# A change to a kernel

A Trainium2 kernel in raw Bass. Each change is traced through the code before it is run; then its result is given, and at the end why.

## The inputs

From the reference program:

~~~python
kernel_name = 'mk_seq_postln_d1_jaxref_r8_24fc2b'
~~~

The reference program's inputs, by name, type and shape:

~~~text
L0_attn_x: float32 [8, 512, 128]
L0_attn_norm_w: float32 [128]
L0_attn_in_proj_w: float32 [512, 128]
L0_attn_conv_w: float32 [256, 1, 4]
L0_attn_conv_b: float32 [256]
L0_attn_x_proj_w: float32 [96, 256]
L0_attn_dt_proj_w: float32 [256, 64]
L0_attn_dt_proj_b: float32 [256]
L0_attn_A_log: float32 [256, 16]
L0_attn_D: float32 [256]
L0_attn_out_proj_w: float32 [128, 256]
L0_ffn_w_gate: int32 [384, 128]
L0_ffn_w_up: int32 [384, 128]
L0_ffn_w_down: int32 [128, 384]
~~~

## The kernel

This version passes the check below. Parts that the changes do not touch are left out, as marked.

~~~python
import concourse.bass as bass
from concourse import mybir
from contextlib import ExitStack
def mamba_swiglu_postln(nc, x, norm_w, in_w, conv_w, conv_b, xp_w, dt_w, dt_b, a_log, d_skip, out_w,
                        gate_w, up_w, down_w, out):
    f32, f32r, i32 = mybir.dt.float32, mybir.dt.float32r, mybir.dt.int32
    ALU, ACT, AX = mybir.AluOpType, mybir.ActivationFunctionType, mybir.AxisListType
    P = 128
    B, T, M = x.shape
    TILES = T // P
    DI = out_w.shape[1]
    HALVES = DI // P
    NS = a_log.shape[1]
    R = dt_w.shape[1]
    TAPS = conv_w.shape[2]
    NL = 4
    DB = P // NL
    BLOCKS = P // DB
    CHUNKS = NS // NL
    QUADS = HALVES * CHUNKS
    GROUPS = BLOCKS * QUADS
    HID = gate_w.shape[0] // P
    XB = R + NS
    XC = XB + NS
# ... lines 25 to 27 left out
    DECAYS = 3
    ctx = ExitStack()
    with ctx:
# ... lines 31 to 36 left out
        def sem(name):
            return ctx.enter_context(nc.semaphore(name))
        tap_t = sb("tap_t", [M, HALVES, TAPS, P])
        res_t = sb("res_t", [M, HALVES, P])
        xb_t = sb("xb_t", [P, HALVES, XC])
        dt_t = sb("dt_t", [R, HALVES, P])
# ... lines 43 to 47 left out
        nw = sb("nw", [M, 1])
        cw = sb("cw", [P, HALVES, TAPS])
        cb = sb("cb", [P, HALVES])
        dtb = sb("dtb", [P, HALVES])
        dsk = sb("dsk", [P, HALVES])
        a_exp = sb("a_exp", [P, CHUNKS * HALVES * BLOCKS])
        a_neg = sb("a_neg", [P, CHUNKS * HALVES * BLOCKS])
        ident = sb("ident", [P, P])
        pick = sb("pick", [XC, 2 * CHUNKS, P])
        gather = sb("gather", [P, DB])
        powm = sb("powm", [P, B * TILES])
        x_all = sb("x_all", [P, B * TILES, M])
        x_ss = sb("x_ss", [P, B * TILES])
        x_ms = sb("x_ms", [P, B * TILES])
        x_rs = sb("x_rs", [P, B * TILES])
        hx = sb("hx", [P, TILES, M])
        h_t = sb("h_t", [M, TAPS - 1 + T])
        z_abs, z_pos, z_e, z_wm, z_ln = [sb(f"z_{n}", [P, HALVES, T]) for n in ("abs", "pos", "e", "wm", "ln")]
        z_w, delta, du = z_abs, z_ln, z_wm
        xd = pair("xd", [XC, T])
        u = pair("u_", [P, HALVES, T])
        sres = pair("sres", [P, HALVES, T])
        delta_rep = sb("delta_rep", [P, HALVES, BLOCKS, T])
        du_rep = sb("du_rep", [P, HALVES, BLOCKS, T])
        b_rep = pair("b_rep", [P, CHUNKS, T])
        y_out = pair("y_out", [P, TILES, M])
        prod_all = sb("prod", [P, 2, BLOCKS, T])
        prod = [prod_all[:, i, :, :] for i in range(2)]
        state = sb("state", [P, BLOCKS, T])
        weighted = pair("weighted", [P, BLOCKS, T])
        x_sq = prod_all[:, :, :, :].rearrange("p a c f -> p (a c f)")
        def room(buf):
            flat, at = buf.rearrange("p c t -> p (c t)"), [0]
            def cut(rows, cols, dt=f32):
                at[0] += cols
                assert at[0] <= BLOCKS * T
                return flat[0:rows, at[0] - cols:at[0]].bitcast(dt)
            return cut
        cut = room(state[:, :, :])
        in_raw = cut(P, 2 * HALVES * M).rearrange("p (c m) -> p c m", m=M)
        xp_raw, dt_raw = cut(XC, DI), cut(P, HALVES * R).rearrange("p (h r) -> p h r", r=R)
        al_raw, out_raw = cut(HALVES * BLOCKS, DB * NS), cut(M, DI)
        al_q = sb("al_q", [HALVES * BLOCKS, CHUNKS, P])
        cut = room(weighted[0][:, :, :])
        gate_raw, up_raw = [cut(P, HID * M, i32).rearrange("p (b m) -> p b m", m=M) for _ in range(2)]
        down_raw = cut(M, HID * P, i32)
        cut = room(weighted[1][:, :, :])
        gate_f, up_f = [cut(P, HID * M).rearrange("p (b m) -> p b m", m=M) for _ in range(2)]
        down_f = cut(M, HID * P)
        cut = room(delta_rep[:, 0, :, :])
        in_tap = cut(P, HALVES * TAPS * M).rearrange("p (h j m) -> p h j m", h=HALVES, j=TAPS)
        g = sb("g", [P, HALVES, T])
# ... lines 100 to 106 left out
        x1 = sb("x1", [P, TILES, M])
        x1_hi = sb("x1_hi", [M, T], f32r)
        x1_lo = sb("x1_lo", [M, T], f32r)
        g_th = sb("g_th", [P, 2, T])
        g_act = sb("g_act", [P, HID, T])
# ... lines 112 to 118 left out
        decay_ps = [pb(f"decay_ps{i}") for i in range(DECAYS)]
        c_ps = pb("c_ps")
        y_ps = pb("y_ps")
        dense_ps = [pb(f"dense_ps{i}") for i in range(3)]
        ld_x0 = sem("ld_x0")
        ld_x = sem("ld_x")
# ... lines 125 to 130 stand in the diff
        consts0 = sem("consts0")
        ident_ready = sem("ident_ready")
        consts = sem("consts")
        pad_ready = sem("pad_ready")
        in_scaled = sem("in_scaled")
        wt_turned = sem("wt_turned")
        wt_taken = sem("wt_taken")
        ffn_float = sem("ffn_float")
        al_sorted = sem("al_sorted")
        a_exped = sem("a_exped")
        a_ready = sem("a_ready")
        skip_ready = sem("skip_ready")
        ms_step = sem("ms_step")
        ms_ready = sem("ms_ready")
        rs_ready = sem("rs_ready")
        hx_ready = sem("hx_ready")
        full = [sem(f"full{i}") for i in range(3)]
        taken = [sem(f"taken{i}") for i in range(3)]
# ... lines 149 to 159 stand in the diff
        c_ready = sem("c_ready")
        weighted_ready = sem("weighted_ready")
        summed = sem("summed")
        g_ready = sem("g_ready")
        r1_ready = sem("r1_ready")
        ln1_step = sem("ln1_step")
# ... lines 166 to 178 left out
        y_free = [sem(f"y_free{i}") for i in range(2)]
        PLAN = [["C", "S", "h", "xs0", "proj"],
                ["C", "S", "xs1", "res0"],
                ["C", "res1", "S", "xd"],
                ["C", "S", "z0", "z1", "x1"],
                ["C", "S", "gate0", "up0", "gate1", "up1", "gate2"],
# ... lines 185 to 198 stand in the diff
                self.scan = 0 <= k0 < B
                self.ins = k0 < B - 1
                self.outs = k0 > 0
                self.now, self.next = k0 % 2, (k0 + 1) % 2
                self.names = jobs_of(k0)
                earlier = [n for k in range(-1, k0) for n in jobs_of(k)]
                self.before = [sum(BANK[n] == b for n in earlier) for b in range(3)]
            def count(self, each, batch, n):
                return each * (self.k0 + batch) + n + each * self.ahead
            def wait(self, eng, s, each, batch, n):
                if each * (self.k0 + batch) + n > 0:
                    eng.wait_ge(s, self.count(each, batch, n))
            def job_count(self, name, less=0):
                mine = [n for n in self.names if BANK[n] == BANK[name]]
                at = self.before[BANK[name]] + mine.index(name) + 1 - less
                return at, at + sum(b == BANK[name] for b in BANK.values()) * self.ahead
            def wait_full(self, eng, name):
                eng.wait_ge(full[BANK[name]], self.job_count(name)[1])
            def wait_taken(self, eng, name):
                eng.wait_ge(taken[BANK[name]], self.job_count(name)[1])
            def wait_free(self, eng, name):
                at, value = self.job_count(name, 1)
                if at > 0:
                    eng.wait_ge(taken[BANK[name]], value)
            def ps(self, name):
                return dense_ps[BANK[name]]
            def take(self, ins, name):
                ins.then_inc(taken[BANK[name]], 1)
        def run(eng, iteration):
            for k in (-1, 0):
                iteration(Iteration(k))
            with eng.Fori(0, (B - 2) // 2) as i:
                for k in (1, 2):
                    iteration(Iteration(k, 2 * i))
            for k in (B - 1, B):
                iteration(Iteration(k))
        block = ctx.enter_context(nc.Block())
        @block.sync
        def _(sp):
            for s in y_free:
                sp.sem_inc(s, 16)
            xv = x.rearrange("b (i t) m -> t (b i) m", t=P)
            sp.dma_start(x_all[:, 0:TILES, :], xv[:, 0:TILES, :]).then_inc(ld_x0, 16)
            sp.dma_start(xp_raw[:, :], xp_w).then_inc(ld_xp, 16)
            sp.dma_start(dt_raw[:, :, :], dt_w.rearrange("(h d) r -> d h r", h=HALVES)).then_inc(ld_xp, 16)
            sp.dma_start(x_all[:, TILES:, :], xv[:, TILES:, :]).then_inc(ld_x, 16)
            sp.dma_start(gate_raw[:, :, :], gate_w.rearrange("(b h) m -> h b m", h=P)).then_inc(ld_ffn, 16)
# ... lines 246 to 255 stand in the diff
                if it.ins:
                    halves = [value(it.count(HALVES, 1, h + 1)) for h in range(HALVES)]
                if it.outs:
# ... lines 259 to 270 stand in the diff
                    sp.dma_start(rows.rearrange("(i t) m -> t i m", t=P), y_out[it.next][:, :, :]
                                 ).then_inc(y_free[it.next], 16)
            run(sp, iteration)
            for s in y_free:
                sp.wait_ge(s, 16 + 16 * (B // 2))
        @block.tensor
# ... lines 277 to 296 stand in the diff
                e = HALVES * BLOCKS
                for q in range(CHUNKS):
                    turn(y_ps[:, q * e:(q + 1) * e], al_q[:, q, :], ident[0:e, 0:e])
                for h in range(HALVES):
# ... lines 301 to 307 stand in the diff
                        last = turn(ps[:, b * P:(b + 1) * P], w(b), ident[:, :])
                    last.then_inc(wt_turned, 1)
            def spread_c(it, quad):
                it.wait(pe, weighted_ready, QUADS, 0, quad)
                mm(c_ps[:, :], pick[:, CHUNKS + quad % CHUNKS, :], xd[it.now][:, :], start=True, stop=True
                   ).then_inc(c_ready, 1)
            def sum_states(it, quad, batch=0):
                h, q = quad // CHUNKS, quad % CHUNKS
                it.wait(pe, weighted_ready, QUADS, batch, quad + 1)
                if q == 0:
                    it.wait(pe, g_ready, HALVES, batch, h)
                    side = it.now if batch == 0 else it.next
                    mm(y_ps[:, :], skip_t[:, h, :], u[side][:, h, :], start=True, stop=False)
                for c in range(BLOCKS):
                    last = mm(y_ps[DB * c:DB * c + DB, :], gather[:, :], weighted[quad % 2][:, c, :],
                              start=False, stop=(q == CHUNKS - 1), tile_position=(0, DB * c))
                last.then_inc(summed, 1)
            def job(it, name):
                ps, kind, n = it.ps(name), name, 0
                if name != "x1" and name[-1].isdigit():
                    kind, n = name[:-1], int(name[-1])
                it.wait_free(pe, name)
                if kind == "h":
                    it.wait(pe, hx_ready, 1, 1, 1)
                    for i in range(TILES):
                        last = turn(ps[:, i * P:(i + 1) * P], hx[:, i, :], ident[:, :])
                elif kind == "xs":
                    if n == 0:
                        it.wait_taken(pe, "h")
                        if it.k0 == -1:
                            pe.wait_ge(pad_ready, 1)
                    for j in range(TAPS):
                        last = mm(ps[:, :], tap_t[:, n, j, :], h_t[:, j:j + T], start=(j == 0), stop=(j == TAPS - 1))
                elif kind == "res":
                    last = mm(ps[:, :], res_t[:, n, :], h_t[:, TAPS - 1:], start=True, stop=True)
                elif kind == "xd":
                    it.wait_taken(pe, "xs0")
                    it.wait_taken(pe, "xs1")
                    for h in range(HALVES):
                        last = mm(ps[0:XC, :], xb_t[:, h, :], u[it.next][:, h, :],
                                  start=(h == 0), stop=(h == HALVES - 1))
                elif kind == "z":
                    it.wait_taken(pe, "xd")
                    last = mm(ps[:, :], dt_t[:, n, :], xd[it.next][0:R, :], start=True, stop=True)
                elif kind == "b":
                    last = mm(ps[:, :], pick[:, n, :], xd[it.next][:, :], start=True, stop=True)
                elif kind == "proj":
                    it.wait(pe, g_ready, HALVES, -1, HALVES)
                    for i in range(TILES):
                        for h in range(HALVES):
                            last = mm(ps[:, i * P:(i + 1) * P], g[:, h, i * P:(i + 1) * P],
                                      out_t[:, h, :], start=(h == 0), stop=(h == HALVES - 1))
                elif kind == "x1":
                    it.wait(pe, x1_ready, 1, -1, 1)
                    for i in range(TILES):
                        last = turn(ps[:, i * P:(i + 1) * P], x1[:, i, :], ident[:, :])
                elif kind in ("gate", "up"):
                    if name == "gate0":
                        it.wait(pe, x1_hi_ready, 1, -1, 1)
                        it.wait_taken(pe, "x1")
                    w = (gate_t if kind == "gate" else up_t)[:, n, :]
                    mm(ps[:, :], w, x1_hi[:, :], start=True, stop=False)
                    last = mm(ps[:, :], w, x1_lo[:, :], start=False, stop=True)
                elif kind == "down":
                    it.wait_taken(pe, f"up{HID - 1}")
                    for i in range(2):
                        for b in range(HID):
                            last = mm(ps[:, i * P:(i + 1) * P], g_act[:, b, (2 * n + i) * P:(2 * n + i + 1) * P],
                                      down_t[:, b, :], start=(b == 0), stop=(b == HID - 1))
# ... lines 377 to 383 stand in the diff
                    for name in names:
                        if name == "C":
                            if it.scan:
                                spread_c(it, quad)
                        elif name == "S":
                            if quad > 0 and it.scan:
                                sum_states(it, quad - 1)
# ... lines 391 to 408 stand in the diff
            act.dma_start(al_raw[:, :], a_log.rearrange("(b d) n -> b (d n)", d=DB)).then_inc(ld_out, 16)
# ... lines 410 to 420 stand in the diff
                A(decay_ps[n % DECAYS][:, :], delta_rep[:, h, c, :], ACT.Exp, scale=a_neg[:, col:col + 1]
                  ).then_inc(decay_ready, 1)
            def shift_scale(it, mv, mv_ready, ve, nm, ve_ready):
                it.wait(act, mv_ready, 1, -1, 1)
                A(ve[:, :], mv[:, :, 1], ACT.Copy, bias=EPS)
                A(nm[:, :], mv[:, :, 0], ACT.Copy, scale=-1.0).then_inc(ve_ready, 1)
            def normalise(it, dst, r, rs, nmr, shift_ready, ready):
                it.wait(act, shift_ready, 1, -1, 1)
                for i in range(TILES):
                    last = A(dst[:, i, :], r[:, i, :], ACT.Identity, scale=rs[:, i:i + 1], bias=nmr[:, i:i + 1])
                last.then_inc(ready, 1)
            def scale_x(it):
                for i in range(TILES):
                    at = (it.k0 + 1 + it.ahead) * TILES + i
                    xk = x_all[:, at, :] if isinstance(at, int) else x_all[:, bass.ds(at, 1), :]
# ... lines 436 to 488 stand in the diff
                    if step == 12:
                        normalise(it, x1, r1, rs1, nmr1, shift1_ready, x1_ready)
                    if step == 16:
                        it.wait_full(act, "x1")
                        A(x1_hi[:, :], it.ps("x1")[:, :], ACT.Copy).then_inc(x1_hi_ready, 1)
                    for b, at in enumerate((18, 19, 21)):
                        if step == at:
                            it.wait_full(act, f"gate{b}")
                            A(g_th[:, b % 2, :], it.ps(f"gate{b}")[:, :], ACT.Tanh, scale=WSCALE / 2
                              ).then_inc(g_th_ready, 1)
                    if step == 29:
                        shift_scale(it, mv2, mv2_ready, ve2, nm2, ve2_ready)
# ... lines 501 to 518 stand in the diff
            TT = pool.tensor_tensor
            pool.memset(ident[:], 0.0).then_inc(consts0, 1)
            pool.memset(powm[:, :], -0.5).then_inc(consts0, 1)
            pool.memset(gather[:, :], 1.0).then_inc(consts0, 1)
            pool.memset(pick[:, :, :], 0.0).then_inc(consts0, 1)
            sel = pool.affine_select
            pool.wait_ge(consts0, 4)
            sel(out=ident[:, :], in_=ident[:, :], compare_op=ALU.not_equal, fill=1.0, base=0,
                pattern=[[-1, P]], channel_multiplier=1).then_inc(ident_ready, 1)
            sel(out=gather[:, :], in_=gather[:, :], compare_op=ALU.is_ge, fill=0.0, base=0,
                pattern=[[-NL, DB]], channel_multiplier=1).then_inc(consts0, 1)
            sel(out=pick[:], in_=pick[:], compare_op=ALU.not_equal, fill=1.0, base=-R,
                pattern=[[-NL, 2 * CHUNKS], [0, DB], [-1, NL]], channel_multiplier=1).then_inc(consts0, 1)
            pool.wait_ge(consts0, 6)
            sel(out=gather[:, :], in_=gather[:, :], compare_op=ALU.is_ge, fill=0.0, base=NL - 1,
                pattern=[[NL, DB]], channel_multiplier=-1).then_inc(consts, 1)
            pool.wait_ge(ms_ready, 1)
            TT(x_rs[:, 0:TILES], x_ms[:, 0:TILES], powm[:, 0:TILES], ALU.pow).then_inc(rs_ready, 1)
            def late_setup():
                pool.wait_ge(ld_ffn, 48)
                pool.tensor_copy(gate_f[:], gate_raw[:]).then_inc(ffn_float, 1)
                pool.tensor_copy(up_f[:], up_raw[:]).then_inc(ffn_float, 1)
                pool.tensor_copy(down_f[:], down_raw[:]).then_inc(ffn_float, 1)
                pool.wait_ge(ms_ready, 2)
                TT(x_rs[:, TILES:], x_ms[:, TILES:], powm[:, TILES:], ALU.pow).then_inc(rs_ready, 1)
            def multiply(it, quad):
# ... lines 545 to 551 stand in the diff
                    prev.wait_taken(pool, "b3")
                b = b_rep[it.now][:, q, :].unsqueeze(1).broadcast_to([P, BLOCKS, T])
                TT(prod[quad % 2][:, :, :], du_rep[:, h, :, :], b, ALU.mult).then_inc(prod_ready, 1)
            def error(it, h):
                it.wait(pool, wm_ready, 1, 1, 1)
                TT(z_wm[:, h, :], z_e[:, h, :], z_wm[:, h, :], ALU.subtract).then_inc(soft_step, 1)
            def soften(it, h):
                it.wait(pool, ln_ready, 1, 1, 1)
                TT(z_ln[:, h, :], z_ln[:, h, :], z_pos[:, h, :], ALU.add).then_inc(soft_step, 1)
                it.wait(pool, soft_step, 4, 1, 3 + h)
                TT(delta[:, h, :], z_ln[:, h, :], z_wm[:, h, :], ALU.add).then_inc(delta_ready, 1)
            def scale_u(it, h):
                it.wait(pool, delta_ready, HALVES, 1, h + 1)
                if h == HALVES - 1:
                    it.wait(pool, decay_ready, GROUPS, 0, GROUPS)
                TT(du[:, h, :], delta[:, h, :], u[it.next][:, h, :], ALU.mult).then_inc(du_ready, 1)
            def scale_shift(it, ve, nm, ve_ready, rs, nmr, rs_ready_, shift_ready):
                it.wait(pool, ve_ready, 1, -1, 1)
                TT(rs[:, :], ve[:, :], powm[:, 0:TILES], ALU.pow).then_inc(rs_ready_, 1)
                it.wait(pool, rs_ready_, 1, -1, 1)
                TT(nmr[:, :], nm[:, :], rs[:, :], ALU.mult).then_inc(shift_ready, 1)
            def iteration(it):
                if it.k0 == -1:
                    late_setup()
                    return
                for quad in range(1, QUADS):
                    if it.scan:
                        if it.k0 == 0 and quad == 1:
                            pool.wait_ge(prod_ready, 1)
                        multiply(it, quad)
                    if it.outs and quad == 2:
                        scale_shift(it, ve1, nm1, ve1_ready, rs1, nmr1, rs1_ready, shift1_ready)
                    if it.ins and quad == 5:
                        error(it, 0)
                        error(it, 1)
                    if it.ins and quad == 6:
                        soften(it, 0)
                        scale_u(it, 0)
                    if it.ins and quad == 7:
# ... lines 591 to 593 left out
                if it.ins:
                    multiply(Iteration(it.k0 + 1, it.ahead), 0)
# ... lines 596 to 598 left out
        def _(dve):
            TT, TS, STT = dve.tensor_tensor, dve.tensor_scalar, dve.scalar_tensor_tensor
            def mean_square(n, lo, hi):
                flat = x_all[:, lo:hi, :].rearrange("p t m -> p (t m)")
                TT(x_sq[:, lo * M:hi * M], flat, flat, ALU.mult).then_inc(ms_step, 1)
                dve.wait_ge(ms_step, 2 * n - 1)
                dve.tensor_reduce(out=x_ss[:, lo:hi], in_=x_sq[:, lo * M:hi * M].rearrange("p (t m) -> p t m", m=M),
                                  op=ALU.add, axis=AX.X).then_inc(ms_step, 1)
                dve.wait_ge(ms_step, 2 * n)
                TS(x_ms[:, lo:hi], x_ss[:, lo:hi], 1.0 / M, EPS, ALU.mult, ALU.add).then_inc(ms_ready, 1)
            dve.memset(h_t[:, 0:TAPS - 1], 0.0).then_inc(pad_ready, 1)
            dve.wait_ge(ld_x0, 16)
            mean_square(1, 0, TILES)
            dve.wait_ge(ld_in, 16)
            dve.wait_ge(ld_cw, 16)
            for h in range(HALVES):
                for j in range(TAPS):
# ... lines 616 to 633 stand in the diff
                last.then_inc(skip_ready, 1)
                dve.wait_ge(ld_out, 32)
                dve.tensor_copy(al_q[:, :, :].rearrange("b q (d n) -> b q d n", n=NL),
                                al_raw[:, :].rearrange("b (d q n) -> b q d n", q=CHUNKS, n=NL)).then_inc(al_sorted, 1)
                dve.wait_ge(ld_x, 16)
                mean_square(2, TILES, B * TILES)
                dve.wait_ge(wt_turned, 4)
                dve.tensor_copy(out_t[:, :, :], y_ps[:, P:(1 + HALVES) * P].rearrange("p (h m) -> p h m", h=HALVES)
                                ).then_inc(wt_taken, 1)
                for n, (dst, ps) in enumerate(zip((gate_t, up_t, down_t), decay_ps)):
                    dve.wait_ge(wt_turned, 5 + n)
# ... lines 645 to 668 stand in the diff
                it.wait(dve, weighted_ready, QUADS, 0, n // BLOCKS)
                it.wait(dve, decay_ready, GROUPS, 0, n + 1)
                if n % BLOCKS == 0:
                    it.wait(dve, prod_ready, QUADS, 0, n // BLOCKS + 1)
                dve.tensor_tensor_scan(state[:, n % BLOCKS, :], decay_ps[n % DECAYS][:, :],
                                       prod[n // BLOCKS % 2][:, n % BLOCKS, :], 0.0,
                                       ALU.mult, ALU.add).then_inc(scanned, 1)
            def weigh(it, quad):
                it.wait(dve, scanned, GROUPS, 0, BLOCKS * (quad + 1))
                it.wait(dve, summed, QUADS, 0, quad - 1)
                it.wait(dve, c_ready, QUADS, 0, quad + 1)
                TT(weighted[quad % 2][:, :, :], state[:, :, :],
                   c_ps[:, :].unsqueeze(1).broadcast_to([P, BLOCKS, T]), ALU.mult).then_inc(weighted_ready, 1)
            def combine(it, h, batch):
                side = it.now if batch == 0 else it.next
                it.wait(dve, summed, QUADS, batch, CHUNKS * (h + 1))
                TT(g[:, h, :], y_ps[:, :], sres[side][:, h, :], ALU.mult).then_inc(g_ready, 1)
            def dense(it, step):
                if it.outs:
                    if step == 2:
                        combine(it, 1, -1)
                    if step == 6:
                        it.wait_full(dve, "proj")
                        lo = (it.k0 - 1 + it.ahead) * TILES
                        xk = x_all[:, lo:lo + TILES, :] if isinstance(lo, int) else x_all[:, bass.ds(lo, TILES), :]
                        it.take(STT(out=r1[:, :, :], in0=xk, scalar=2.0,
                                    in1=it.ps("proj")[:, :].rearrange("p (i m) -> p i m", m=M),
                                    op0=ALU.mult, op1=ALU.add), "proj")
                        it.wait_taken(dve, "proj")
# ... lines 698 to 700 left out
                    if step == 7:
# ... lines 702 to 704 left out
                    if step == 16:
                        it.wait(dve, x1_hi_ready, 1, -1, 1)
                        it.take(TT(x1_lo[:, :], it.ps("x1")[:, :], x1_hi[:, :].bitcast(f32), ALU.subtract), "x1")
                if it.scan and step == 18:
                    combine(it, 0, 0)
                if it.outs:
                    for b, (at, then) in enumerate(((19, 20), (20, 21), (22, 23))):
                        if step == then:
                            it.wait_full(dve, f"up{b}")
                            it.wait_taken(dve, f"gate{b}")
                            it.take(TT(g_act[:, b, :], g_act[:, b, :], it.ps(f"up{b}")[:, :], ALU.mult), f"up{b}")
                    for b, (at, then) in enumerate(((19, 20), (20, 21), (22, 23))):
                        if step == at:
                            it.wait(dve, g_th_ready, HID, -1, b + 1)
                            it.take(STT(out=g_act[:, b, :], in0=g_th[:, b % 2, :], scalar=1.0,
                                        in1=it.ps(f"gate{b}")[:, :], op0=ALU.add, op1=ALU.mult), f"gate{b}")
                    if step in (26, 27):
                        n = step - 26
                        it.wait_full(dve, f"down{n}")
                        it.take(STT(out=r2[:, 2 * n:2 * n + 2, :],
                                    in0=it.ps(f"down{n}")[:, 0:2 * M].rearrange("p (i m) -> p i m", m=M),
                                    scalar=SILU2, in1=x1[:, 2 * n:2 * n + 2, :],
                                    op0=ALU.mult, op1=ALU.add), f"down{n}")
                    if step == 27:
# ... lines 729 to 733 left out
                    if step == 28:
# ... lines 735 to 737 left out
            def iteration(it):
                if it.k0 == -1:
# ... lines 740 to 743 left out
                for n in range(GROUPS):
                    if it.outs and n in (7, 28):
                        it.wait(dve, ln1_step if n == 7 else ln2_step, 1, -1, 1)
                    if it.scan:
                        scan(it, n)
                        if n % BLOCKS == BLOCKS - 1:
                            weigh(it, n // BLOCKS)
                    dense(it, n)
            run(dve, iteration)
_NAMES = ["x", "norm_w", "in_proj_w", "conv_w", "conv_b", "x_proj_w", "dt_proj_w", "dt_proj_b", "A_log", "D",
# ... lines 754 to 770 left out
~~~

## The check

Each version is built for the chip and then run in the instruction-level simulator with its race detector on. The run must end, and the outputs must be finite and agree with the reference within bounds. A version can fail by a data race, a semaphore race, a deadlock, NaN or inf, wrong values, a read of memory that it has not written, or a refusal by the build. The simulator fills memory that was never written with NaN and refuses most reads of bytes that still belong to an earlier tile. The race detector takes semaphore waits and drains, with what follows from them, as order. Queue order serves between TensorE's matmuls and transposes, except in the row-tile case below; on another engine it does not order a compute instruction's write after an earlier compute instruction's read, whatever the distance. It also counts as data races, when nothing orders them, two engines on one PSUM bank and 32-partition quadrant, reads included; two matmuls from different row tiles of one tiling mode into one bank and quadrant; and two Pool instructions in which different Q7 cores both read or both write the same 16 partitions, the cores being counted from each operand's start partition. A wait on an engine's compute instruction covers its earlier compute instructions. Most reads of SBUF or PSUM bytes last written under another tensor's name are refused, padding included.

## Change 1, to the kernel above

~~~diff
--- before.py
+++ after.py
@@ -125,6 +125,7 @@
         ld_in = sem("ld_in")
         ld_xp = sem("ld_xp")
         ld_cw = sem("ld_cw")
+        ld_nw = sem("ld_nw")
         ld_vec = sem("ld_vec")
         ld_out = sem("ld_out")
         ld_ffn = sem("ld_ffn")
@@ -149,11 +150,13 @@
         z_step = sem("z_step")
         wm_ready = sem("wm_ready")
         ln_ready = sem("ln_ready")
+        ln0_ready = sem("ln0_ready")
+        head_step = sem("head_step")
         soft_step = sem("soft_step")
         delta_ready = sem("delta_ready")
         du_ready = sem("du_ready")
-        delta_in = [sem(f"delta_in{h}") for h in range(HALVES)]
-        du_in = [sem(f"du_in{h}") for h in range(HALVES)]
+        delta_in = [[sem(f"delta_in{h}_{c}") for c in range(BLOCKS)] for h in range(HALVES)]
+        du_in = [[sem(f"du_in{h}_{c}") for c in range(BLOCKS)] for h in range(HALVES)]
         decay_ready = sem("decay_ready")
         prod_ready = sem("prod_ready")
         scanned = sem("scanned")
@@ -185,14 +188,15 @@
                 ["C", "S", "up2", "b0", "b1"],
                 ["C", "S", "down0", "down1", "b2", "b3"],
                 ["C", "S"]]
-        BANK = {"h": 0, "xs0": 1, "proj": 2, "xs1": 0, "res0": 2, "res1": 1, "xd": 0, "z0": 1, "z1": 2, "x1": 0,
+        BANK = {"h": 0, "xs0": 1, "proj": 2, "xs1": 0, "res0": 2, "res1": 1, "xd": 0, "z0": 2, "z1": 1, "x1": 0,
                 "gate0": 1, "up0": 2, "gate1": 0, "up1": 1, "gate2": 2, "up2": 0, "b0": 1, "b1": 2,
                 "down0": 0, "down1": 1, "b2": 2, "b3": 0}
         ALL_JOBS = [name for quad in PLAN for name in quad if name in BANK]
         OUT_JOBS = [n for n in ALL_JOBS if n in ("proj", "x1") or n[:-1] in ("gate", "up", "down")]
         IN_JOBS = [n for n in ALL_JOBS if n not in OUT_JOBS]
+        HEAD_JOBS = ["h", "xs0", "xs1", "res0", "xd", "res1", "z0", "z1", "b0", "b1", "b2", "b3"]
         def jobs_of(k):
-            return IN_JOBS if k < 1 else OUT_JOBS if k > B - 2 else ALL_JOBS
+            return HEAD_JOBS if k < 0 else IN_JOBS if k < 1 else OUT_JOBS if k > B - 2 else ALL_JOBS
         class Iteration:
             def __init__(self, k0, ahead=0):
                 self.k0, self.ahead = k0, ahead
@@ -246,10 +250,9 @@
             sp.dma_start(up_raw[:, :, :], up_w.rearrange("(b h) m -> h b m", h=P)).then_inc(ld_ffn, 16)
             sp.dma_start(down_raw[:, :], down_w).then_inc(ld_ffn, 16)
             y_rows = out.rearrange("b t m -> (b t) m")
-            def replicate(dst, src, h, landed):
-                for c in range(BLOCKS):
-                    rows = src[c * DB:(c + 1) * DB, h, :].unsqueeze(1).broadcast_to([DB, NL, T])
-                    sp.dma_start(dst[:, h, c, :], rows).then_inc(landed[h], 16)
+            def replicate(dst, src, h, c, landed):
+                rows = src[c * DB:(c + 1) * DB, h, :].unsqueeze(1).broadcast_to([DB, NL, T])
+                sp.dma_start(dst[:, h, c, :], rows).then_inc(landed[h][c], 16)
             def iteration(it):
                 def value(v):
                     return v if isinstance(v, int) else sp.snap(v)
@@ -259,12 +262,18 @@
                     done, row = value(it.count(1, -1, 1)), value((it.k0 - 1 + it.ahead) * T)
                 if it.ins:
                     sp.wait_ge(delta_ready, halves[0])
-                    replicate(delta_rep, delta, 0, delta_in)
+                    for c in range(BLOCKS if it.k0 > -1 else 1):
+                        replicate(delta_rep, delta, 0, c, delta_in)
                     sp.wait_ge(du_ready, halves[0])
-                    replicate(du_rep, du, 0, du_in)
+                    for c in range(BLOCKS):
+                        if it.k0 == -1 and c > 0:
+                            replicate(delta_rep, delta, 0, c, delta_in)
+                        replicate(du_rep, du, 0, c, du_in)
                     sp.wait_ge(du_ready, halves[1])
-                    replicate(delta_rep, delta, 1, delta_in)
-                    replicate(du_rep, du, 1, du_in)
+                    for c in range(BLOCKS):
+                        replicate(delta_rep, delta, 1, c, delta_in)
+                    for c in range(BLOCKS):
+                        replicate(du_rep, du, 1, c, du_in)
                 if it.outs:
                     rows = y_rows[row:row + T, :] if isinstance(row, int) else y_rows[bass.ds(row, T), :]
                     sp.wait_ge(y_ready, done)
@@ -277,20 +286,20 @@
         def _(pe):
             mm, turn = pe.matmul, pe.transpose
             pe.wait_ge(ident_ready, 1)
-            pe.wait_ge(ld_in, 16)
-            for h in range(HALVES):
-                last = turn(decay_ps[2][:, h * P:(h + 1) * P], in_raw[:, HALVES + h, :], ident[:, :])
-            last.then_inc(wt_turned, 1)
             pe.wait_ge(in_scaled, 1)
             for h in range(HALVES):
                 for j in range(TAPS):
                     last = turn(dense_ps[1 + h][:, j * P:(j + 1) * P], in_tap[:, h, j, :], ident[:, :])
             last.then_inc(wt_turned, 1)
-            pe.wait_ge(ld_xp, 32)
-            for h in range(HALVES):
-                turn(c_ps[:, h * P:h * P + XC], xp_raw[:, h * P:(h + 1) * P], ident[0:XC, 0:XC])
-                last = turn(c_ps[0:R, (2 + h) * P:(3 + h) * P], dt_raw[:, h, :], ident[:, :])
-            last.then_inc(wt_turned, 1)
+            def early_weights():
+                for h in range(HALVES):
+                    last = turn(decay_ps[2][:, h * P:(h + 1) * P], in_raw[:, HALVES + h, :], ident[:, :])
+                last.then_inc(wt_turned, 1)
+                pe.wait_ge(ld_xp, 32)
+                for h in range(HALVES):
+                    turn(c_ps[:, h * P:h * P + XC], xp_raw[:, h * P:(h + 1) * P], ident[0:XC, 0:XC])
+                    last = turn(c_ps[0:R, (2 + h) * P:(3 + h) * P], dt_raw[:, h, :], ident[:, :])
+                last.then_inc(wt_turned, 1)
             def late_weights():
                 pe.wait_ge(ld_out, 32)
                 pe.wait_ge(al_sorted, 1)
@@ -301,7 +310,7 @@
                     last = turn(y_ps[:, (1 + h) * P:(2 + h) * P], out_raw[:, h * P:(h + 1) * P], ident[:, :])
                 last.then_inc(wt_turned, 1)
                 pe.wait_ge(ffn_float, 3)
-                pe.wait_ge(wt_taken, 1)
+                pe.wait_ge(wt_taken, 2)
                 for ps, w in zip(decay_ps, (lambda b: gate_f[:, b, :], lambda b: up_f[:, b, :],
                                             lambda b: down_f[:, b * P:(b + 1) * P])):
                     for b in range(HID):
@@ -377,7 +386,17 @@
                 last.then_inc(full[BANK[name]], 1)
             def iteration(it):
                 if it.k0 == -1:
-                    pe.wait_ge(wt_taken, 3)
+                    for name in it.names:
+                        if name == "xs0":
+                            early_weights()
+                            pe.wait_ge(wt_taken, 1)
+                        if name == "res0":
+                            pe.wait_ge(wt_taken, 3)
+                        if name == "b0":
+                            late_weights()
+                            pe.wait_ge(consts, 1)
+                        job(it, name)
+                    return
                 if it.k0 == 0:
                     pe.wait_ge(skip_ready, 1)
                 for quad, names in enumerate(PLAN):
@@ -391,18 +410,14 @@
                             if quad == 0 and it.outs:
                                 sum_states(it, QUADS - 1, -1)
                         elif name in it.names:
-                            if name == "b0" and it.k0 == -1:
-                                pe.wait_ge(consts, 1)
                             job(it, name)
-                    if it.k0 == -1 and quad == 1:
-                        late_weights()
             run(pe, iteration)
         @block.scalar
         def _(act):
             A = act.activation
             act.dma_start(in_raw[:, :, :], in_w.rearrange("(c d) m -> d c m", d=P)).then_inc(ld_in, 16)
             act.dma_start(cw[:, :, :], conv_w.rearrange("(h d) o j -> d h (o j)", h=HALVES)).then_inc(ld_cw, 16)
-            act.dma_start(nw[:, :], norm_w.rearrange("(m o) -> m o", o=1)).then_inc(ld_vec, 16)
+            act.dma_start(nw[:, :], norm_w.rearrange("(m o) -> m o", o=1)).then_inc(ld_nw, 16)
             with nc.allow_non_contiguous_dma(reason="a few vectors, once"):
                 for dst, src in ((cb, conv_b), (dtb, dt_b), (dsk, d_skip)):
                     act.dma_start(dst[:, :], src.rearrange("(h d) -> d h", h=HALVES)).then_inc(ld_vec, 16)
@@ -410,11 +425,10 @@
             act.dma_start(out_raw[:, :], out_w).then_inc(ld_out, 16)
             act.wait_ge(ld_cw, 16)
             A(a_exp[:, 0:1], cw[:, 0, 0:1], ACT.Silu)
-            act.wait_ge(ld_vec, 16 * 4)
             def exp_decay(it, n):
                 h, q, c = n // (CHUNKS * BLOCKS), n // BLOCKS % CHUNKS, n % BLOCKS
-                if n % (CHUNKS * BLOCKS) == 0:
-                    it.wait(act, delta_in[h], 16 * BLOCKS, 0, 16 * BLOCKS)
+                if q == 0:
+                    it.wait(act, delta_in[h][c], 16, 0, 16)
                 last = n - DECAYS if n >= DECAYS else (GROUPS - 1 - n) // DECAYS * DECAYS + n - GROUPS
                 it.wait(act, scanned, GROUPS, 0, last + 1)
                 col = (q * HALVES + h) * BLOCKS + c
@@ -436,53 +450,56 @@
                     rk = x_rs[:, at:at + 1] if isinstance(at, int) else x_rs[:, bass.ds(at, 1)]
                     last = A(hx[:, i, :], xk, ACT.Copy, scale=rk)
                 last.then_inc(hx_ready, 1)
+            def silu(it, name, dst, h):
+                it.wait_full(act, f"{name}{h}")
+                it.take(A(dst[it.next][:, h, :], it.ps(f"{name}{h}")[:, :], ACT.Silu,
+                          bias=cb[:, h:h + 1] if name == "xs" else 0.0), f"{name}{h}")
+            def z_parts(it, h):
+                name = f"z{h}"
+                it.wait_full(act, name)
+                A(z_abs[:, h, :], it.ps(name)[:, :], ACT.Abs, bias=dtb[:, h:h + 1]).then_inc(z_step, 1)
+                it.take(A(z_pos[:, h, :], it.ps(name)[:, :], ACT.Relu, bias=dtb[:, h:h + 1]), name)
+            def take_b(it, q):
+                it.wait_full(act, f"b{q}")
+                it.take(A(b_rep[it.next][:, q, :], it.ps(f"b{q}")[:, :], ACT.Copy), f"b{q}")
             def dense(it, step):
                 if it.ins:
                     if step == 0:
-                        if it.k0 < 1:
-                            act.wait_ge(rs_ready, it.k0 + 2)
+                        if it.k0 == 0:
+                            act.wait_ge(rs_ready, 2)
                         scale_x(it)
                     if step == 2:
                         it.wait_full(act, "h")
                         it.take(A(h_t[:, TAPS - 1:], it.ps("h")[:, :], ACT.Copy, scale=nw[:, 0:1]), "h")
                     if step == 10:
                         it.wait(act, g_ready, HALVES, -1, HALVES)
-                        for h in range(HALVES):
-                            it.wait_full(act, f"xs{h}")
-                            it.take(A(u[it.next][:, h, :], it.ps(f"xs{h}")[:, :], ACT.Silu, bias=cb[:, h:h + 1]),
-                                    f"xs{h}")
-                        for h in range(HALVES):
-                            it.wait_full(act, f"res{h}")
-                            it.take(A(sres[it.next][:, h, :], it.ps(f"res{h}")[:, :], ACT.Silu), f"res{h}")
+                        for name, dst in (("xs", u), ("res", sres)):
+                            for h in range(HALVES):
+                                silu(it, name, dst, h)
                     if step == 13:
                         it.wait_full(act, "xd")
                         it.take(A(xd[it.next][:, :], it.ps("xd")[0:XC, :], ACT.Copy), "xd")
                     if step in (15, 16):
-                        h, name = step - 15, f"z{step - 15}"
-                        if h == 0:
+                        if step == 15:
                             it.wait(act, delta_ready, HALVES, 0, HALVES)
-                        it.wait_full(act, name)
-                        A(z_abs[:, h, :], it.ps(name)[:, :], ACT.Abs, bias=dtb[:, h:h + 1]).then_inc(z_step, 1)
-                        it.take(A(z_pos[:, h, :], it.ps(name)[:, :], ACT.Relu, bias=dtb[:, h:h + 1]), name)
+                        z_parts(it, step - 15)
                     if step == 17:
                         it.wait(act, z_step, 4, 1, 2)
                         A(z_e[:, :, :], z_abs[:, :, :], ACT.Exp, scale=-1.0
-                          ).then_inc(z_step, 1 if it.k0 > -1 else 2)
-                    if step == 18 and it.k0 > -1:
+                          ).then_inc(z_step, 1)
+                    if step == 18:
                         it.wait(act, z_step, 4, 1, 3)
                         A(z_w[:, :, :], z_e[:, :, :], ACT.Copy, bias=1.0).then_inc(z_step, 1)
-                    if step == 19 and it.k0 > -1:
-                        it.wait(act, du_in[1], 16 * BLOCKS, 0, 16 * BLOCKS)
+                    if step == 19:
+                        it.wait(act, prod_ready, QUADS, 0, CHUNKS + 1)
                         it.wait(act, z_step, 4, 1, 4)
                         A(z_wm[:, :, :], z_w[:, :, :], ACT.Copy, bias=-1.0).then_inc(wm_ready, 1)
                     if step == 22:
                         it.wait(act, z_step, 4, 1, 3)
-                        it.wait(act, delta_in[1], 16 * BLOCKS, 0, 16 * BLOCKS)
                         A(z_ln[:, :, :], z_e[:, :, :], ACT.Ln, bias=1.0).then_inc(ln_ready, 1)
                     for q, at in enumerate((23, 24, 27, 28)):
                         if step == at:
-                            it.wait_full(act, f"b{q}")
-                            it.take(A(b_rep[it.next][:, q, :], it.ps(f"b{q}")[:, :], ACT.Copy), f"b{q}")
+                            take_b(it, q)
                 if it.outs:
                     if step == 8:
                         shift_scale(it, mv1, mv1_ready, ve1, nm1, ve1_ready)
@@ -501,18 +518,43 @@
                     if step == 31:
                         act.wait_ge(y_free[it.next], 16 + 16 * ((it.k0 - 1) // 2) + 8 * it.ahead)
                         normalise(it, y_out[it.next], r2, rs2, nmr2, shift2_ready, y_ready)
+            def head(it):
+                act.wait_ge(rs_ready, 1)
+                scale_x(it)
+                act.wait_ge(ld_nw, 16)
+                it.wait_full(act, "h")
+                it.take(A(h_t[:, TAPS - 1:], it.ps("h")[:, :], ACT.Copy, scale=nw[:, 0:1]), "h")
+                act.wait_ge(ld_vec, 16 * 3)
+                silu(it, "xs", u, 0)
+                silu(it, "xs", u, 1)
+                silu(it, "res", sres, 0)
+                it.wait_full(act, "xd")
+                it.take(A(xd[it.next][:, :], it.ps("xd")[0:XC, :], ACT.Copy), "xd")
+                silu(it, "res", sres, 1)
+                for h in range(HALVES):
+                    z_parts(it, h)
+                    act.wait_ge(z_step, 2 * h + 1)
+                    A(z_e[:, h, :], z_abs[:, h, :], ACT.Exp, scale=-1.0).then_inc(z_step, 1)
+                    act.wait_ge(z_step, 2 * h + 2)
+                    A(z_ln[:, h, :], z_e[:, h, :], ACT.Ln, bias=1.0).then_inc((ln0_ready, ln_ready)[h], 1)
+                    if h == 0:
+                        take_b(it, 0)
+                act.wait_ge(wt_taken, 4)
+                A(a_exp[:, :], y_ps[:, 0:CHUNKS * HALVES * BLOCKS], ACT.Exp).then_inc(a_exped, 1)
+                for q in range(1, CHUNKS):
+                    take_b(it, q)
+                act.wait_ge(a_ready, 1)
+                act.wait_ge(wt_taken, 7)
             def iteration(it):
+                if it.k0 == -1:
+                    head(it)
+                    return
                 if it.scan:
                     exp_decay(it, 0)
                 for n in range(GROUPS):
                     if it.scan and n + 1 < GROUPS:
                         exp_decay(it, n + 1)
                     dense(it, n)
-                if it.k0 == -1:
-                    act.wait_ge(wt_taken, 4)
-                    A(a_exp[:, :], y_ps[:, 0:CHUNKS * HALVES * BLOCKS], ACT.Exp).then_inc(a_exped, 1)
-                    act.wait_ge(a_ready, 1)
-                    act.wait_ge(wt_taken, 7)
             run(act, iteration)
         @block.gpsimd
         def _(pool):
@@ -545,7 +587,8 @@
                 h, q = quad // CHUNKS, quad % CHUNKS
                 it.wait(pool, scanned, GROUPS, 0, BLOCKS * (quad - 1))
                 if q == 0:
-                    it.wait(pool, du_in[h], 16 * BLOCKS, 0, 16 * BLOCKS)
+                    for c in range(BLOCKS):
+                        it.wait(pool, du_in[h][c], 16, 0, 16)
                 if quad == 0:
                     prev = Iteration(it.k0 - 1, it.ahead)
                     prev.wait_taken(pool, "b2")
@@ -616,18 +659,18 @@
                     last = TS(in_tap[:, h, j, :], in_raw[:, h, :], cw[:, h, j:j + 1], None, ALU.mult)
             last.then_inc(in_scaled, 1)
             dve.wait_ge(wt_turned, 1)
-            dve.tensor_copy(res_t[:, :, :].rearrange("p c d -> p (c d)"), decay_ps[2][:, 0:HALVES * P]
-                            ).then_inc(wt_taken, 1)
-            dve.wait_ge(wt_turned, 2)
             for h in range(HALVES):
                 last = dve.tensor_copy(tap_t[:, h, :, :].rearrange("p c d -> p (c d)"), dense_ps[1 + h][:, :])
             last.then_inc(wt_taken, 1)
+            dve.wait_ge(wt_turned, 2)
+            dve.tensor_copy(res_t[:, :, :].rearrange("p c d -> p (c d)"), decay_ps[2][:, 0:HALVES * P]
+                            ).then_inc(wt_taken, 1)
             dve.wait_ge(wt_turned, 3)
             dve.tensor_copy(xb_t[:, :, :], c_ps[:, 0:HALVES * P].rearrange("p (h r) -> p h r", h=HALVES)[:, :, 0:XC])
             dve.tensor_copy(dt_t[:, :, :], c_ps[0:R, HALVES * P:2 * HALVES * P].rearrange(
                 "p (h d) -> p h d", h=HALVES)).then_inc(wt_taken, 1)
             def late_setup():
-                dve.wait_ge(ld_vec, 16 * 4)
+                dve.wait_ge(ld_vec, 16 * 3)
                 dve.wait_ge(ident_ready, 1)
                 for h in range(HALVES):
                     last = TS(skip_t[:, h, :], ident[:, :], dsk[:, h:h + 1], None, ALU.mult)
@@ -645,24 +688,24 @@
                     dve.tensor_copy(dst[:, :, :].rearrange("p b h -> p (b h)"), ps[:, 0:HID * P]
                                     ).then_inc(wt_taken, 1)
             def soften_first():
-                dve.wait_ge(z_step, 4)
-                TS(z_wm[:, :, :], z_e[:, :, :], 1.0, -1.0, ALU.add, ALU.add).then_inc(wm_ready, 1)
-                dve.wait_ge(wm_ready, 1)
-                TT(z_wm[:, :, :], z_e[:, :, :], z_wm[:, :, :], ALU.subtract).then_inc(soft_step, 2)
-                dve.wait_ge(ln_ready, 1)
                 for h in range(HALVES):
+                    dve.wait_ge(z_step, 2 * h + 2)
+                    TS(z_wm[:, h, :], z_e[:, h, :], 1.0, -1.0, ALU.add, ALU.add).then_inc((head_step, wm_ready)[h], 1)
+                    dve.wait_ge((head_step, wm_ready)[h], 1)
+                    TT(z_wm[:, h, :], z_e[:, h, :], z_wm[:, h, :], ALU.subtract).then_inc(soft_step, 1)
+                    dve.wait_ge((ln0_ready, ln_ready)[h], 1)
                     TT(z_ln[:, h, :], z_ln[:, h, :], z_pos[:, h, :], ALU.add).then_inc(soft_step, 1)
-                    dve.wait_ge(soft_step, 3 + h)
+                    dve.wait_ge(soft_step, 2 * h + 2)
                     TT(delta[:, h, :], z_ln[:, h, :], z_wm[:, h, :], ALU.add).then_inc(delta_ready, 1)
                     dve.wait_ge(delta_ready, h + 1)
                     TT(du[:, h, :], delta[:, h, :], u[0][:, h, :], ALU.mult).then_inc(du_ready, 1)
                 dve.wait_ge(a_exped, 1)
                 TS(a_neg[:, :], a_exp[:, :], -1.0, None, ALU.mult).then_inc(a_ready, 1)
             def multiply_first():
-                dve.wait_ge(du_in[0], 16 * BLOCKS)
                 first = Iteration(-1)
                 first.wait_taken(dve, "b0")
                 for c in range(BLOCKS):
+                    dve.wait_ge(du_in[0][c], 16)
                     last = TT(prod[0][:, c, :], du_rep[:, 0, c, :], b_rep[0][:, 0, :], ALU.mult)
                 last.then_inc(prod_ready, 1)
             def scan(it, n):
~~~

### Trace

1. The hunks in order, with HALVES=2, CHUNKS=4 (`b0`..`b3`), BLOCKS=4, QUADS=8, GROUPS=32, TAPS=4, where the plan's names and the indexing fit these values.
 - Semaphores: adds `ld_nw`, `ln0_ready`, `head_step`; `delta_in` and `du_in` become one per half and block.
 - `BANK`: z0 moves from 1 to 2, z1 from 2 to 1. `HEAD_JOBS` gives iteration -1 its own order.
 - SP: `replicate` takes a single block c; iteration -1 interleaves delta_rep and du_rep copies.
 - PE setup: tap transposes come first (dense_ps[1], [2]); the res, xb and dt transposes move to `early_weights` (decay_ps[2], c_ps); the decay_ps reuse wait becomes `wt_taken` 2.
 - PE iteration -1: walks `it.names`, with weight transposes in between.
 - ACT: nw is loaded on `ld_nw`; `exp_decay` waits per block; `silu`, `z_parts`, `take_b` are factored out; two steady waits change; a new `head` replaces iteration -1 of `dense`.
 - Pool: `multiply` waits on four `du_in` semaphores.
 - DVE: tap copy before res copy; `ld_vec` 48; `soften_first` per half; `multiply_first` waits per block.

2. Load semaphores. Does any waiter still expect nw on `ld_vec`? cb, dtb and dsk give 48, matched by `act.wait_ge(ld_vec, 16 * 3)` and DVE's `dve.wait_ge(ld_vec, 16 * 3)`. The read of `nw[:, 0:1]` in `head` follows `act.wait_ge(ld_nw, 16)`. Every full count is waited for, as the Trainium skill's DMA page demands. Closed.

3. Weight counts. PE increments `wt_turned`: 1 for taps, 2 for res, 3 for xp/dt. DVE waits 1 and copies dense_ps[1], [2] (`wt_taken` 1); waits 2 and copies decay_ps[2] (2); waits 3 and copies c_ps (3). PE needs `wt_taken` 1 before xs0 (bank 1) and 3 before res0 (bank 2). Job h, which comes before any of these waits, writes dense_ps[0], which holds no tap transposes. `late_weights` reuses decay_ps, of which only decay_ps[2] was read, by the second copy, so 2 suffices. In_raw's load is covered for PE through `in_scaled`, which follows DVE's `ld_in` wait. Closed.

4. Per-block DMA semaphores. Each sees one 16 per iteration. `exp_decay` at q==0 waits `delta_in[h][c]` with each=16, so n=0..3 covers half 0 and n=16..19 covers half 1. Step 22 drops the wait on `delta_in[1]`: by then ACT has issued `exp_decay` up to n=23, past n=16..19, so it has itself waited for all four. Step 19 replaces `du_in[1]` by `prod_ready` 5, reached by `multiply` of quad 4, which waits all four `du_in[1][c]`. Closed.

5. First-iteration z counts. `z_parts` adds 1 to `z_step` and the exp adds 1, per half: 1, 2, 3, 4. The total 4 agrees with `it.wait(act, z_step, 4, 1, 2)` at the next iteration. `soft_step` gets two per half, 4 in total; `wm_ready` and `ln_ready` get one each, from h=1 only. DVE's `soften_first` waits 2h+2 for z_step, then `head_step` or `wm_ready`, then the log. These counts agree.

6. Bank bookkeeping under the new `BANK`. Iteration -1, per bank in `HEAD_JOBS` order:
 - bank 0: h, xs1, xd, b3;
 - bank 1: xs0, res1, z1, b0;
 - bank 2: res0, z0, b1, b2.
 Iteration 0 uses `IN_JOBS`, whose per-bank order is the same. In the full plan the bank 1 sequence is xs0, res1, z1, gate0, up1, b0, down1, with z1 taken at step 16 and b0 at step 23, so the order of taking agrees there.

7. Does `head` on ACT take in the same per-bank order? Takes by line: h (bank 0, count 1), xs0 (bank 1, 1), xs1 (bank 0, 2), res0 (bank 2, 1), xd (bank 0, 3), res1 (bank 1, 2). Then the loop at h=0: `z_parts(it, 0)` takes z0 (bank 2, count 2), then Exp and Ln, then `if h == 0: take_b(it, 0)`. Only at h=1 does `z_parts(it, 1)` take z1. So ACT asks for b0 before it takes z1, and both are in bank 1.

8. The values for that place. `take_b(it, 0)` calls `it.wait_full(act, "b0")`. In bank 1, b0 has index 3, so `job_count` gives 4, and ACT waits `full[1] >= 4`. PE's increments of full[1] are xs0, res1, z1 (3) and then b0 (4).

9. Can PE issue b0 with z1 untaken? `job` begins with `it.wait_free(pe, name)`. For b0, `job_count("b0", 1)` gives 3 + 1 - 1 = 3, so PE waits `taken[1] >= 3`. Apart from b0's own take, which needs b0 issued, increments of taken[1] in iteration -1 come only from ACT's takes of xs0 and res1 (2 so far) and z1. The third is z1's Relu in `z_parts(it, 1)`, behind ACT's wait in its own program order. DVE's takes are all under `it.outs`, false for k0=-1, and even those are later. `taken[1]` stays at 2.

10. Does execution surely get there? z0 needs taken[2] ≥ 1 (res0) and xd taken; z1 needs taken[1] ≥ 2 (res1); all are taken before ACT reaches z0. PE then runs `late_weights`, which waits `ld_out`, `al_sorted`, `ffn_float` and `wt_taken` 2. The first three come from DMAs, DVE's `late_setup` and Pool's `late_setup`. The printed `late_setup` lines wait on DMAs and on `wt_turned` values from PE. DVE lines 740 to 743 are left out, so whether `soften_first` precedes `late_setup` is not shown. If it does, it stalls at h=1 on `z_step` 4, and PE then sits at `al_sorted` instead. In both cases z1 is not taken and b0 is not issued: ACT holds at `full[1] >= 4`, and the cycle stays closed.

11. Would another fault come before it? Delta_rep is written by DMA only after `delta_ready`, at whose point PE's reads of in_tap (inside delta_rep) precede the taken tap weights through xs0, u, xd and z0. Half 0's z_e, z_ln and z_wm writes are ordered by the waits of step 5. The hx write in `head` follows `rs_ready` 1. PE in `early_weights` writes decay_ps[2] and c_ps while DVE reads dense_ps[1] and [2], which are different banks. No earlier race is seen in the printed lines.

12. Weighing: the cycle is ACT at `wait_full("b0")` (needs PE's b0), PE at or before `wait_free("b0")` (needs z1 taken), and z1's take behind ACT's wait. It comes from z1 sharing bank 1 with b0, while `take_b(it, 0)` stands between the halves. It holds on every schedule, in the first iteration, before any output is written. The forecast is a deadlock.

Verdict before the run: it deadlocks (chance of passing: 3 in 100).

### Result

The version deadlocked.

~~~text
DeadlockException: Deadlock detected!
simulate(): machine quiescent with 46 timeline(s) still parked — deadlock:
  core 0 I-1834: parked on SemWait { wait: SyncWait { sync_type: semaphore, id: 156, ant_name: Some("prod_ready"), wait_mode: sem_ge_imm, wait_value: Some(1), wait_reg: None }, receive_overhead_ns: 35 }
  core 0 I-2163: parked on SemWait { wait: SyncWait { sync_type: semaphore, id: 131, ant_name: Some("z_step"), wait_mode: sem_ge_imm, wait_value: Some(4), wait_reg: None }, receive_overhead_ns: 7 }
  core 0 I-254: parked on SemWait { wait: SyncWait { sync_type: semaphore, id: 129, ant_name: Some("taken1"), wait_mode: sem_ge_imm, wait_value: Some(3), wait_reg: None }, receive_overhead_ns: 29 }
[cut]
~~~

## Trying a fix

Steps 7 to 9 found it: `taken1` >= 3 is PE's b0 wait, `z_step` >= 4 is DVE's half 1, `prod_ready` >= 1 is Pool's; the rest is cut. b0's take must follow z1's. The early `a_exped` also uncovers `take_b(it, 1)` for Pool's quad 1: a wait is needed.

~~~diff
--- before.py
+++ after.py
@@ -538,6 +538,5 @@
                     act.wait_ge(z_step, 2 * h + 2)
                     A(z_ln[:, h, :], z_e[:, h, :], ACT.Ln, bias=1.0).then_inc((ln0_ready, ln_ready)[h], 1)
-                    if h == 0:
-                        take_b(it, 0)
+                take_b(it, 0)
                 act.wait_ge(wt_taken, 4)
                 A(a_exp[:, :], y_ps[:, 0:CHUNKS * HALVES * BLOCKS], ACT.Exp).then_inc(a_exped, 1)
@@ -622,4 +621,5 @@
                         if it.k0 == 0 and quad == 1:
                             pool.wait_ge(prod_ready, 1)
+                            Iteration(-1).wait_taken(pool, "b1")
                         multiply(it, quad)
                     if it.outs and quad == 2:
~~~

With both halves of z taken first, `taken[1]` reaches 3 and PE issues b0. `multiply_first` waits only for b0, so Pool's added wait, `taken[2]` >= 3 (res0, z0, b1), orders its quad 1 read of `b_rep`; quad 2 is covered by `scanned`, which follows all of `head`. ACT now takes each bank's jobs in PE's order, and none of these increments in `head` waits for Pool's quad 1, so no new cycle arises. The remaining risk is a fault in the left-out lines or in the weakened steady waits. Chance of passing: 85 in 100.

The patched version passed the check.

The run confirms that taking b0 after z1 opens the cycle; the patched version was not run on a chip. The patch cures the fault. It gives up b0's take between the two halves of z in `head`, and keeps the rest of the change. Pool's wait for b1 orders the quad 1 read by the code, but no run tested that hunk alone, so its need is not proven by a run.

## Why change 1 failed

A bank's next job needs the take of the job before it, so a consumer must take a bank's jobs in the order in which the producer issues them. This comes from the counts in `wait_free` and `wait_full`. Before the change z1 was taken at step 16 and b0 at step 23, in different banks (2 and 1).

The second fault is one of cover: a wait covers only what was ordered before the increments that it counts. Before the change `a_exped` followed the takes of b0 to b3, so Pool had b1 through DVE.

A chip would hang too: the waits are real semaphore waits, and the Trainium skill's page on debugging hangs names unsatisfiable waits as a cause.

The trace in hindsight. The forecast was right, by the true cause. Steps 7 to 9 decided it, and they hold. Step 10's list of the `late_setup` waits is short: DVE's also waits for `ident_ready` and, in `mean_square`, for `ms_step`, and Pool's for `ms_ready` 2, none of which depends on the cycle.

Step 10 rested on left-out DVE lines, offering PE stalled at `al_sorted` as an alternative. The result settles that: PE had passed `al_sorted`, so DVE's `late_setup` had signalled it before DVE stalled at half 1.

Step 11 left one thing unlooked at: `a_exped` now precedes the takes of b1 to b3, so `prod_ready` 1 no longer covers b1 for Pool's quad 1 in iteration 0. The deadlock came before that read, so no run showed it as a fault. The patched version keeps the early `a_exped` and has Pool wait for b1's take; quads 2 and 3 are ordered through `scanned`, because `exp_decay` follows all of `head` on ACT.

To carry over. When jobs are moved between PSUM banks or reordered on the consumer, list for each bank the producer's issue order and the consumer's take order. Where the producer waits for each job's take before it issues the bank's next job, a consumer that waits for a later job before taking an earlier one in the same bank deadlocks. When an increment moves ahead of other work on its engine, look for readers that relied on it to cover that work.
